# A change to a kernel

A Trainium2 kernel in raw Bass. Each change is traced through the code before it is run; then its result is given, and at the end why.

## The inputs

The reference program's inputs, by name, type and shape:

~~~text
x: float32 [32, 128, 128]
ctx_1024: float32 [32, 128, 128]
L0_xattn_Wi_w: float32 [8, 384]
L0_xattn_Wi_b: float32 [8]
L0_xattn_Wf_w: float32 [8, 384]
L0_xattn_Wf_b: float32 [8]
L0_xattn_gn_w: float32 [128]
L0_xattn_gn_b: float32 [128]
L0_ffn_gate_w: float32 [128, 8]
L0_ffn_w1: float32 [8, 128, 512]
L0_ffn_w2: float32 [8, 512, 128]
L1_xattn_w_q: float32 [128, 1024]
L1_xattn_w_k: float32 [128, 1024]
L1_xattn_w_v: float32 [128, 1024]
L1_xattn_w_o: float32 [1024, 128]
L1_ffn_Win: float32 [128, 64]
L1_ffn_bin_: float32 [64]
L1_ffn_W1: float32 [64, 16]
L1_ffn_b1: float32 [64, 16]
L1_ffn_W2: float32 [64, 16]
L1_ffn_b2: float32 [64]
L1_ffn_Wout: float32 [64, 128]
L1_ffn_bout: float32 [128]
~~~

## The kernel

This version passes the check below. Parts that the changes do not touch are left out, as marked.

~~~python
from contextlib import ExitStack
import concourse.bass as bass
from concourse import mybir
F32 = mybir.dt.float32
F32R = mybir.dt.float32r
BF16 = mybir.dt.bfloat16
U32 = mybir.dt.uint32
ALU = mybir.AluOpType
ACT = mybir.ActivationFunctionType
AX = mybir.AxisListType.X
P = 128
G = 4
T = G * P
H0, D0 = 8, 16
E0, F0 = 8, 512
FC = F0 // P
NU = E0 * FC
H1, D1 = 16, 64
HQ = 4
NK = (H1 // HQ) * G
MI = 8
ROW2 = 32
BIG = 1e30
UNIT_AT = [16, 18, 20, 22, 24, 26]
LAG = 3
HS_AT = {21: 0, 25: 1, 31: 2}
MLP_AT = 8
EPS = 1e-5
class Group:
    def __init__(self, base, off=0):
        self.base, self.off = base, off
    def count(self, per, n):
        return self.base * per + (self.off * per + n)
    def known(self):
        return isinstance(self.base, int)
    def shift(self, d):
        return Group(self.base, self.off + d)
class Signal:
    def __init__(self, sem, per):
        self.sem, self.per = sem, per
    def at(self, g, n=None):
        v = g.count(self.per, self.per if n is None else n)
        return max(v, 0) if isinstance(v, int) else v
class Chain:
    def __init__(self, signal, eng):
        self.s, self.eng = signal, eng
    def begin(self, g):
        self.g, self.n = g, 0
    def link(self, ins):
        self.n += 1
        ins.then_inc(self.s.sem, 1)
        self.eng.wait_ge(self.s.sem, self.s.at(self.g, self.n))
    def end(self):
        assert self.n == self.s.per, (self.n, self.s.per)
def build(nc, x, ctx_in, Wi_w, Wi_b, Wf_w, Wf_b, gn_w, gn_b, gate_w, w1, w2, w_q, w_k, w_v, w_o,
          Win, bin_, W1, b1, W2, b2, Wout, bout, out):
    NG = x.shape[0] // G
# ... lines 58 to 60 left out
    with ExitStack() as es:
        def sb(name, shape, dt=F32):
            return es.enter_context(nc.sbuf_tensor(name, shape, dt))
        def sig(name, per):
            return Signal(es.enter_context(nc.semaphore(name)), per)
        bank = [es.enter_context(nc.psum_tensor(f"bank{i}", [P, T], F32)) for i in range(8)]
        UP = bank[0:3]
        YB = bank[3:5]
        TB = bank[5]
        XB = bank[6]
        HB = bank[7]
        PTB = [XB, UP[2]]
        KB = [[UP[1], UP[0], UP[2], UP[0]]] + [[UP[1], UP[0], TB, UP[2]]] * 3
# ... lines 74 to 85 left out
        wgc = sb("wgc", [P, ROW2 * 2])
        gbias = sb("gbias", [ROW2 * 2, 1])
        gnw = sb("gnw", [P, P])
        gnb = sb("gnb", [P, P])
        wgate = sb("wgate", [P, E0])
        w1h, w1l = sb("w1h", [P, E0, F0], F32R), sb("w1l", [P, E0, F0], F32R)
        w2h, w2l = sb("w2h", [P, NU, P], F32R), sb("w2l", [P, NU, P], F32R)
        wqk_h, wqk_l = sb("wqk_h", [P, H1, P], F32R), sb("wqk_l", [P, H1, P], F32R)
        wvo_h, wvo_l = sb("wvo_h", [P, H1, P], F32R), sb("wvo_l", [P, H1, P], F32R)
        f_in = sb("f_in", [P, MI * P])
        f_bias = sb("f_bias", [P, MI])
        f_out = sb("f_out", [P, MI, P])
        f_last = sb("f_last", [P, P])
        x0, c0 = sb("x0", [P, G, P]), sb("c0", [P, G, P])
        xh = sb("xh", [P, G, P])
        xhT, cT = sb("xhT", [P, G, P]), sb("cT", [P, G, P])
        caug = sb("caug", [P, G, H0, D0 + 1])
        irow, frow = sb("irow", [H0, T]), sb("frow", [H0, T])
        trow = sb("trow", [H0, T])
        acat = sb("acat", [P, T])
        mhl = sb("mhl", [ROW2 * 2, G, P], F32R)
        acol, emd = sb("acol", [P, G, H0]), sb("emd", [P, G, H0])
        work = sb("work", [P, 5632])
        qm = work[:, 0:2048].rearrange("p (n h i) -> p n h i", n=2, h=H0)
        ex = work[:, 2048:3072].rearrange("p (n h i) -> p n h i", n=2, h=4)
        pr = work[:, 3072:4608].rearrange("p (n h i) -> p n h i", n=3, h=HQ)
        pts = work[:, 4608:5632].rearrange("p (n h i) -> p n h i", n=2, h=HQ)
        hs = sb("hs", [P, G * H0, D0 + 1])
        hn = sb("hn", [P, G * H0, D0])
        hq = work[:, 2048:2560].rearrange("p (r d) -> p r d", d=D0)
        sm = sb("sm", [P, 8, 32])
        stats = [sm[:, 6:8, :].rearrange("p a r -> p (a r)")[:, 6 * G * i:6 * G * i + 6 * G].rearrange("p (b s) -> p b s", s=6)
                 for i in range(2)]
        mv = [sb(f"mv{i}", [P, G, 2]) for i in range(4)]
        rstd = [sb(f"rstd{i}", [P, 32 if i == 4 else G]) for i in range(5)]
        x1, x2, x3 = sb("x1", [P, G, P]), sb("x2", [P, G, P]), sb("x3", [P, G, P])
        xh2T = sb("xh2T", [P, G, P])
        x2h, x2l = sb("x2h", [P, T], F32R), sb("x2l", [P, T], F32R)
        logit = sb("logit", [P, G, E0])
        top = sb("top", [P, G, 8])
        topi = sb("topi", [P, G, 8], U32)
        topf = sb("topf", [P, G, 2])
        pe12 = sb("pe12", [P, 4, G])
        comb = sb("comb", [P, 3, G, E0])
        chl = sb("chl", [ROW2 * 2, T], F32R)
        cb = sb("cb", [P, 2, T])
        yacc = sb("yacc", [P, G, P])
        ytmp = sb("ytmp", [P, 2, T])
        uh = sb("uh", [P, HQ, T], F32R)
        ul = sb("ul", [P, HQ, T], F32R)
        cA = sb("cA", [P, G, P])
        cTh, cTl = sb("cTh", [P, G, P], F32R), sb("cTl", [P, G, P], F32R)
        xg = sb("xg", [P, G, P])
        x3h, x3l = sb("x3h", [P, G, P], F32R), sb("x3l", [P, G, P], F32R)
        vv = [cb[:, 0, :], cb[:, 1, :], ytmp[:, 0, :], ytmp[:, 1, :]]
        pm = sb("pm", [P, 3, 3, HQ])
        xh4T = work[:, 3072:3584]
        fh = work[:, 4608:5632].rearrange("p (n t) -> p n t", n=2)
        res = sb("res", [P, G, P])
        x3b = res
        gate_in = es.enter_context(nc.semaphore("gate_in"))
        affine_in = es.enter_context(nc.semaphore("affine_in"))
        set_pool = es.enter_context(nc.semaphore("set_pool"))
        blank = es.enter_context(nc.semaphore("blank"))
        stage_in = [es.enter_context(nc.semaphore(f"stage_in{i}")) for i in range(6)]
        stage_hi = es.enter_context(nc.semaphore("stage_hi"))
        stage_lo = es.enter_context(nc.semaphore("stage_lo"))
        qk_in = es.enter_context(nc.semaphore("qk_in"))
        vo_in = es.enter_context(nc.semaphore("vo_in"))
        dve_first = es.enter_context(nc.semaphore("dve_first"))
        gates_folded = es.enter_context(nc.semaphore("gates_folded"))
        fold_in = es.enter_context(nc.semaphore("fold_in"))
        set_pe = es.enter_context(nc.semaphore("set_pe"))
        set_act = es.enter_context(nc.semaphore("set_act"))
        set_dve = es.enter_context(nc.semaphore("set_dve"))
        ffn_in = es.enter_context(nc.semaphore("ffn_in"))
        ffn_fold = es.enter_context(nc.semaphore("ffn_fold"))
        ffn_pe = es.enter_context(nc.semaphore("ffn_pe"))
        zeroed = es.enter_context(nc.semaphore("zeroed"))
# ... lines 165 to 192 left out
        ca_turned, cth_ready, ctl_ready = sig("ca_turned", 1), sig("cth_ready", 1), sig("ctl_ready", 1)
        xh3_ready, xh3_turned = sig("xh3_ready", 1), sig("xh3_turned", 1)
        x3h_ready, x3l_ready = sig("x3h_ready", 1), sig("x3l_ready", 1)
        u_done, uh_ready, ul_ready = sig("u_done", H1), sig("uh_ready", H1), sig("ul_ready", H1)
        v_done, v_ready = sig("v_done", NK), sig("v_ready", NK)
        a_done, a_max, p_exp = sig("a_done", NK), sig("a_max", NK), sig("p_exp", NK)
        r_ready, p_ready = sig("r_ready", NK), sig("p_ready", NK)
        pt_done, pts_ready, pv_done = sig("pt_done", NK), sig("pts_ready", NK), sig("pv_done", NK)
        x3_ready, x3b_ready = sig("x3_ready", 1), sig("x3b_ready", 1)
        xh4_ready, xh4_turned, xh4T_ready = sig("xh4_ready", 1), sig("xh4_turned", 1), sig("xh4T_ready", 1)
        fu_done, fh_ready, fd_done = sig("fu_done", MI), sig("fh_ready", MI), sig("fd_done", MI)
        res_ready = sig("res_ready", 1)
        selw = ytmp[0:ROW2 * 2, :, :].rearrange("p a (h i) -> p (a h) i", i=P)
        w1row = x1[:, :, :].rearrange("p b d -> p (b d)"), x2[:, :, :].rearrange("p b d -> p (b d)")
        yrow = yacc[:, :, :].rearrange("p b d -> p (b d)")
        win_s, wout_s, b2_rep = yrow[:, 0:64], yrow[0:64, 64:192], yrow[0:64, 192:320]
        bout_row, b2_col = yrow[:, 320:448], yrow[0:64, 448:449]
        bin_c, w1_c, b1_c, w2_c = (logit[:, i, :] for i in range(4))
        wT = work[:, 2048:4096]
# ... lines 212 to 215 left out
        JB = [YB[0], YB[1], UP[2], HB]
# ... lines 217 to 219 left out
        def joined(t, q):
            return t[:, :, :].rearrange("p (i two) d -> p two i d", two=2)[:, q % 2, 4 * (q // 2):4 * (q // 2) + 4]
        def expert_part(e, w1_, w2_):
            if e % 2 == 0:
                return w1_[:, e // 2, :]
            return w2_[:, FC * (e // 2):FC * (e // 2) + FC, :].rearrange("p c d -> p (c d)")
        block = es.enter_context(nc.Block())
        def pick(v, g):
            if g.known():
                return v[g.base + g.off]
            return v[bass.ds(g.base + g.off, 1)].rearrange("o s b d -> (o s) b d")
        def load(sp, signal, dst, src, g):
            sp.dma_start(dst[:, :, :], pick(src, g)).then_inc(signal.sem, 16)
        def store(sp, g):
            sp.dma_start(pick(out_g, g), res[:, :, :]).then_inc(stored.sem, 16)
        def run(body, prologue, epilogue, eng):
            prologue()
            body(Group(0), True, False)
            with eng.Fori(1, NG - 1) as g:
                body(Group(g), True, True)
            body(Group(NG - 1), False, True)
            epilogue(Group(NG - 1))
# ... lines 242 to 284 left out
            def finish(g):
                sp.wait_ge(res_ready.sem, res_ready.at(g))
                store(sp, g)
            def body(g, more, prev):
                if more:
                    sp.wait_ge(x1_ready.sem, x1_ready.at(g))
                    load(sp, x_in, x0, x_g, g.shift(1))
                    sp.wait_ge(caug_ready.sem, caug_ready.at(g))
                    sp.wait_ge(c_turned.sem, c_turned.at(g))
                    load(sp, c_in, c0, c_g, g.shift(1))
                sp.wait_ge(ca_turned.sem, ca_turned.at(g.shift(-1)))
                load(sp, ca_in, cA, c_g, g)
                if prev:
                    finish(g.shift(-1))
# ... lines 299 to 327 left out
            def rsqrt(i, g, var):
                n = var.shape[-1]
                r = rstd[i][:, 0:n]
                pool.wait_ge(ln_var[i].sem, ln_var[i].at(g))
                gp.tensor_tensor(r, var, eps_col[:, 0:n], ALU.add).then_inc(pool_ln[i].sem, 1)
                pool.wait_ge(pool_ln[i].sem, pool_ln[i].at(g))
                gp.tensor_tensor(r, r, neg_half[:, 0:n], ALU.pow).then_inc(ln_rstd[i].sem, 1)
            def masked_queries(g, b):
                if b == 0:
                    pool.wait_ge(xhT_ready.sem, xhT_ready.at(g))
                if b >= 2:
                    pool.wait_ge(s_done.sem, s_done.at(g, 2 * (b - 2) + 2))
                else:
                    pool.wait_ge(s_done.sem, s_done.at(g.shift(-1)))
                gp.tensor_tensor(qm[:, b % 2], xhT[:, b, :].unsqueeze(1).to_broadcast([P, H0, P]),
                                 headmask[:, :].unsqueeze(2).to_broadcast([P, H0, P]),
                                 ALU.mult).then_inc(qm_ready.sem, 1)
            def head_rstd(g, part):
                if part == 0:
                    pool.wait_ge(ln_var[4].sem, ln_var[4].at(g))
                    gp.tensor_tensor(rstd[4][:], sm[:, 5, :], eps_col[:], ALU.add).then_inc(pool_ln[4].sem, 1)
                    pool.wait_ge(pool_ln[4].sem, pool_ln[4].at(g))
                r = rstd[4][:, 8 * part:8 * part + 8]
                gp.tensor_tensor(r, r, neg_half[:, 0:8], ALU.pow).then_inc(ln_rstd[4].sem, 1)
            hb = hn[:].rearrange("p (b h) d -> p b (h d)", b=G)
            row = lambda t: t[:, :].unsqueeze(1).to_broadcast([P, G, P])
            def affine(g):
                pool.wait_ge(hn_scaled.sem, hn_scaled.at(g.shift(-1)))
                gp.tensor_tensor(hb, hb, row(gnw), ALU.mult).then_inc(pool_gn.sem, 1)
                pool.wait_ge(pool_gn.sem, pool_gn.at(g.shift(-1), 1))
                gp.tensor_tensor(hb, hb, row(gnb), ALU.add).then_inc(pool_gn.sem, 1)
            def residual0(g):
                pool.wait_ge(pool_gn.sem, pool_gn.at(g.shift(-1), 2))
                pool.wait_ge(x2_ready.sem, x2_ready.at(g.shift(-1)))
                gp.tensor_tensor(x1[:], hb, x0[:], ALU.add).then_inc(x1_ready.sem, 1)
            def expert_sum(g, e):
                pool.wait_ge(ymul.sem, ymul.at(g, e + 1))
                if e >= 2:
                    pool.wait_ge(yadd.sem, yadd.at(g, e - 1))
                gp.tensor_tensor(yacc[:, :, :].rearrange("p b d -> p (b d)"),
                                 yacc[:, :, :].rearrange("p b d -> p (b d)"), ytmp[:, e % 2, :],
                                 ALU.add).then_inc(yadd.sem, 1)
            def experts(g, more):
                n = g.shift(1)
                if more:
                    rsqrt(0, n, mv[0][:, :, 1])
                    masked_queries(n, 0)
                expert_sum(g, 1)
                if more:
                    masked_queries(n, 1)
                for e in range(2, E0 - 1):
                    expert_sum(g, e)
                    if more and e in (3, 4):
                        masked_queries(n, e - 1)
# ... lines 382 to 404 left out
            def body(g, more, prev):
                experts(g, more)
                attention(g, more)
            def prologue():
                g = Group(0)
                rsqrt(0, g, mv[0][:, :, 1])
                pool.wait_ge(set_pe, n_joined(2, 3))
                for b in range(G):
                    masked_queries(g, b)
                for part in range(4):
                    head_rstd(g, part)
                rsqrt(1, g, mv[1][:, :, 1])
            run(body, prologue, lambda g: None, pool)
        @block.scalar
        def _(act):
            sc = nc.scalar
            act.preload_act_table_set("natural_log_exp_and_others")
            def turned_weights(w, half):
                act.wait_ge(set_pe, n_turned(w, half))
                dst = wT[:, 1024 * (w % 2) + 512 * half:1024 * (w % 2) + 512 * half + 512]
                sc.activation(dst, UP[half][:, :], ACT.Copy).then_inc(set_act, 1)
            def joined_high(w, q):
                act.wait_ge(set_pe, n_joined(w, q))
                sc.activation(joined(wqk_h if w == 1 else wvo_h, q), JB[q][:, :].rearrange("p (i d) -> p i d", i=4),
                              ACT.Copy, scale=D1 ** -0.5 if w == 1 else 1.0).then_inc(set_act, 1)
            def expert_high(e):
                act.wait_ge(stage_in[e % 6], 16 * (e // 6 + 1))
                sc.activation(expert_part(e, w1h, w2h), stage[e % 6], ACT.Copy).then_inc(stage_hi, 1)
            flat = lambda t: t[:].rearrange("p b d -> p (b d)")
            def queries(g):
                act.wait_ge(xh1_turned.sem, xh1_turned.at(g))
                act.wait_ge(s_done.sem, s_done.at(g.shift(-1)))
                sc.activation(flat(xhT), TB[:, :], ACT.Copy).then_inc(xhT_ready.sem, 1)
            def contexts(g):
                act.wait_ge(c_turned.sem, c_turned.at(g))
                act.wait_ge(h_done.sem, h_done.at(g.shift(-1)))
                sc.activation(flat(cT), TB[:, :], ACT.Copy).then_inc(cT_ready.sem, 1)
                sc.activation(caug[:, :, :, 0:D0], c0[:, :, :].rearrange("p b (h d) -> p b h d", h=H0),
                              ACT.Copy).then_inc(caug_ready.sem, 1)
            def gates(g):
                act.wait_ge(gates_done.sem, gates_done.at(g))
                act.wait_ge(dve_rows.sem, dve_rows.at(g.shift(-1)))
                sc.activation(frow[:], TB[ROW2:ROW2 + H0, :], ACT.Identity,
                              bias=gbias[ROW2:ROW2 + H0, :]).then_inc(act_gates.sem, 1)
                sc.activation(irow[:], TB[0:H0, :], ACT.Identity, bias=gbias[0:H0, :]).then_inc(gates_read.sem, 1)
            def softplus(g):
                act.wait_ge(act_gates.sem, act_gates.at(g, 1))
                sc.activation(trow[:], frow[:], ACT.Abs).then_inc(act_gates.sem, 1)
                act.wait_ge(act_gates.sem, act_gates.at(g, 2))
                sc.activation(trow[:], trow[:], ACT.Exp, scale=-1.0).then_inc(act_gates.sem, 1)
                act.wait_ge(act_gates.sem, act_gates.at(g, 3))
                sc.activation(trow[:], trow[:], ACT.Ln, bias=1.0).then_inc(softplus_ready.sem, 1)
            def columns(g):
                act.wait_ge(acat_turned.sem, acat_turned.at(g))
                act.wait_ge(x1_ready.sem, x1_ready.at(g.shift(-1)))
                tb = TB[:, :].rearrange("p (b r) -> p b r", b=G)
                sc.activation(acol[:], tb[:, :, 0:H0], ACT.Copy)
                sc.activation(emd[:], tb[:, :, ROW2:ROW2 + H0], ACT.Exp, scale=-1.0).then_inc(acol_ready.sem, 1)
            def decayed(g, k):
                act.wait_ge(e_added.sem, e_added.at(g, k + 1))
                sc.activation(ex[:, k % 2], ex[:, k % 2], ACT.Exp).then_inc(e_exp.sem, 1)
            def head_outputs(g, b):
                act.wait_ge(h_done.sem, h_done.at(g, 2 * b + 2))
                sc.activation(hs[:, H0 * b:H0 * b + H0, :].rearrange("p h d -> p (h d)"),
                              HB[:, 0:H0 * (D0 + 1)], ACT.Copy).then_inc(hs_ready.sem, 1)
            def tokens2(g):
                act.wait_ge(xh2_turned.sem, xh2_turned.at(g))
                sc.activation(flat(xh2T), TB[:, :], ACT.Copy).then_inc(xh2T_ready.sem, 1)
            def logits(g):
                act.wait_ge(logits_done.sem, logits_done.at(g))
                sc.activation(logit[:].rearrange("p b e -> p (b e)"), TB[:, 0:G * E0], ACT.Copy).then_inc(logits_read.sem, 1)
            def top_weight(g):
                act.wait_ge(top_diff.sem, top_diff.at(g))
                sc.activation(pe12[:, 1, :], pe12[:, 0, :], ACT.Exp).then_inc(top_exp.sem, 1)
            def tokens4(g):
                act.wait_ge(xh4_turned.sem, xh4_turned.at(g))
                sc.activation(xh4T, TB[:, :], ACT.Copy).then_inc(xh4T_ready.sem, 1)
            def mlp_inner(g, c, bank=XB):
                act.wait_ge(fu_done.sem, fu_done.at(g, c + 1))
                if c >= 2:
                    act.wait_ge(fd_done.sem, fd_done.at(g, c - 1))
                sc.activation(fh[:, c % 2, :], bank[:, :], ACT.Relu,
                              bias=f_bias[:, c:c + 1]).then_inc(fh_ready.sem, 1)
            def inner_high(g, u):
                act.wait_ge(up_done.sem, up_done.at(g, u + 1))
                if u >= 4:
                    act.wait_ge(down_done.sem, down_done.at(g, u - 3))
                sc.activation(uh[:, u % 4, :], UP[u % 3][:, :], ACT.Relu).then_inc(hh_ready.sem, 1)
            def experts(g, more, prev):
                n, p = g.shift(1), g.shift(-1)
                for u in range(NU):
# ... lines 496 to 498 left out
                    if u % FC == 1:
# ... lines 500 to 502 left out
                        else:
                            act.wait_ge(ymul.sem, ymul.at(g.shift(-1)))
                        sc.activation(cb[:, e % 2, :], TB[:, :], ACT.Copy).then_inc(cb_ready.sem, 1)
                    if prev:
                        if u == 7:
# ... lines 508 to 527 left out
                    if u == 30:
                        act.wait_ge(ca_turned.sem, ca_turned.at(g))
                        sc.activation(flat(cTh), TB[:, :], ACT.Copy).then_inc(cth_ready.sem, 1)
            def attention(g, more):
                n = g.shift(1)
                def key_side(h):
                    act.wait_ge(u_done.sem, u_done.at(g, h + 1))
                    sc.activation(uh[:, h % HQ, :], KB[h // HQ][h % HQ][:, :], ACT.Copy).then_inc(uh_ready.sem, 1)
                def exponentials(k):
                    act.wait_ge(a_max.sem, a_max.at(g, k + 1))
                    if k >= 3:
                        act.wait_ge(pt_done.sem, pt_done.at(g, k - 2))
                    for i in range(HQ):
                        last = sc.activation(pr[:, k % 3, i, :], YB[k % 2][:, P * i:P * i + P], ACT.Exp,
                                             bias=pm[:, k % 3, 0, i:i + 1], accum_out=pm[:, k % 3, 1, i:i + 1])
                    last.then_inc(p_exp.sem, 1)
                def turned(k):
                    act.wait_ge(pt_done.sem, pt_done.at(g, k + 1))
                    if k >= 2:
                        act.wait_ge(pv_done.sem, pv_done.at(g, k - 1))
                    sc.activation(pts[:, k % 2].rearrange("p h i -> p (h i)"), PTB[k % 2][:, :],
                                  ACT.Copy).then_inc(pts_ready.sem, 1)
                def values(k):
                    act.wait_ge(v_done.sem, v_done.at(g, k + 1))
                    sc.activation(vv[k % 4], UP[1][:, :],
                                  ACT.Copy).then_inc(v_ready.sem, 1)
# ... lines 554 to 581 left out
            def body(g, more, prev):
                experts(g, more, prev)
                attention(g, more)
# ... lines 585 to 618 left out
            def epilogue(g):
                tokens4(g)
                for c in range(MI):
                    mlp_inner(g, c, (XB, UP[0])[c % 2])
            run(body, prologue, epilogue, act)
        @block.vector
        def _(dve):
# ... lines 626 to 628 left out
            def joined_low(w, q):
                dve.wait_ge(set_act, n_joined(w, q))
                hi, lo = (wqk_h, wqk_l) if w == 1 else (wvo_h, wvo_l)
                v.scalar_tensor_tensor(joined(lo, q), JB[q][:, :].rearrange("p (i d) -> p i d", i=4),
                                       D1 ** -0.5 if w == 1 else 1.0, joined(hi, q),
                                       ALU.mult, ALU.subtract).then_inc(set_dve, 1)
            def expert_low(e):
                dve.wait_ge(stage_hi, e + 1)
                v.tensor_tensor(expert_part(e, w1l, w2l), stage[e % 6], expert_part(e, w1h, w2h),
                                ALU.subtract).then_inc(stage_lo, 1)
            def fold_mlp():
                dve.wait_ge(ffn_in, 16 * 25)
                v.tensor_copy(b2_rep, b2_col.to_broadcast([64, P])).then_inc(ffn_fold, 1)
                v.tensor_tensor(bin_c, bin_c, w1_c, ALU.mult).then_inc(ffn_fold, 1)
                for n in range(2):
                    v.tensor_tensor(f_in[:, 512 * n:512 * n + 512].rearrange("p (m i) -> p m i", i=16),
                                    win_s[:, 32 * n:32 * n + 32].unsqueeze(2).to_broadcast([P, 32, 16]),
                                    w1row[n].rearrange("p (m i) -> p m i", i=16), ALU.mult)
                v.tensor_tensor(f_out[:], f_out[:], w2_c.unsqueeze(2).to_broadcast([P, MI, P]), ALU.mult)
                dve.wait_ge(ffn_fold, 2)
                v.tensor_tensor(f_bias[:], bin_c, b1_c, ALU.add).then_inc(ffn_fold, 1)
            flat = lambda t: t[:].rearrange("p b d -> p (b d)")
            def moments(i, g, src):
                ch = ln_chain[i]
                ch.begin(g)
                for b in range(G):
                    last = v.bn_stats(stats[i % 2][:, b, :], src[:, b, :])
                ch.link(last)
                v.memset(spare[:, :], 0.0)
                for b in range(G):
                    last = v.bn_aggr(mv[i][:, b, :], stats[i % 2][:, b, :])
                last.then_inc(ln_var[i].sem, 1)
            def normalise(i, g, src, dst, ready):
                dve.wait_ge(ln_rstd[i].sem, ln_rstd[i].at(g))
                for b in range(G):
                    last = v.tensor_scalar(dst[:, b, :], src[:, b, :], mv[i][:, b, 0:1],
                                           rstd[i][:, b:b + 1], ALU.subtract, ALU.mult)
                last.then_inc(ready.sem, 1)
            def moments0(g):
                dve.wait_ge(x_in.sem, x_in.at(g))
                moments(0, g, x0)
            def normalise0(g):
                dve.wait_ge(xh2_turned.sem, xh2_turned.at(g.shift(-1)))
                normalise(0, g, x0, xh, xh1_ready)
            def gate_rows(g, part):
# ... lines 674 to 679 left out
                elif part == 1:
                    rows.link(v.tensor_tensor(acat[0:H0, :], irow[:], frow[:], ALU.subtract))
                    rows.link(v.tensor_tensor_scan(trow[:], drop[:], acat[0:H0, :], 0.0, ALU.add, ALU.max))
                    v.tensor_tensor(acat[ROW2:ROW2 + H0, :], frow[:], trow[:], ALU.add).then_inc(acat_ready.sem, 1)
                else:
                    dve.wait_ge(d_done.sem, d_done.at(g.shift(-1)))
# ... lines 686 to 689 left out
                    rows.end()
            def decay(g, k, bank=XB):
                b, hf = k // 2, k % 2
                if k == 0:
                    dve.wait_ge(acol_ready.sem, acol_ready.at(g))
                dve.wait_ge(d_done.sem, d_done.at(g, k + 1))
                dve.wait_ge(h_done.sem, h_done.at(g, k - 1))
                v.tensor_tensor(ex[:, k % 2], bank[:, :].rearrange("p (h i) -> p h i", h=4),
                                acol[:, b, 4 * hf:4 * hf + 4].unsqueeze(2).to_broadcast([P, 4, P]),
                                ALU.add).then_inc(e_added.sem, 1)
            def weigh(g, k, bank=XB):
                dve.wait_ge(s_done.sem, s_done.at(g, k + 1))
                dve.wait_ge(e_exp.sem, e_exp.at(g, k + 1))
                v.tensor_tensor(ex[:, k % 2], bank[:, :].rearrange("p (h i) -> p h i", h=4),
                                ex[:, k % 2], ALU.mult).then_inc(c_done.sem, 1)
            def head_norm(g, part):
                R = G * H0
# ... lines 707 to 739 left out
            def moments1(g):
                dve.wait_ge(x1_ready.sem, x1_ready.at(g))
                moments(1, g, x1)
            def normalise1(g):
                dve.wait_ge(xh1_turned.sem, xh1_turned.at(g))
                normalise(1, g, x1, xh, xh2_ready)
            def split_tokens(g):
                dve.wait_ge(xh2T_ready.sem, xh2T_ready.at(g))
                dve.wait_ge(up_done.sem, up_done.at(g.shift(-1)))
                v.tensor_copy(x2h[:], flat(xh2T)).then_inc(dve_split.sem, 1)
                dve.wait_ge(dve_split.sem, dve_split.at(g))
                v.tensor_tensor(x2l[:], flat(xh2T), x2h[:], ALU.subtract).then_inc(x2hl_ready.sem, 1)
            def choose(g, part):
                wide2 = lambda ap: ap.unsqueeze(2).to_broadcast([P, G, E0])
                if part == 0:
# ... lines 755 to 760 left out
                    v.memset(spare[:, :], 0.0)
                    v.tensor_tensor(pe12[:, 0, :], top[:, :, 1], top[:, :, 0], ALU.subtract).then_inc(top_diff.sem, 1)
                    for b in range(G):
                        last = v.max_index(topi[:, b, :], top[:, b, :], logit[:, b, :])
# ... lines 765 to 768 left out
                else:
# ... lines 770 to 776 left out
                    dve.wait_ge(comb_turned.sem, comb_turned.at(g.shift(-1)))
                    v.tensor_tensor(comb[:, 2], comb[:, 0], comb[:, 1], ALU.add).then_inc(comb_ready.sem, 1)
            def expert_rows(g):
                dve.wait_ge(comb_turned.sem, comb_turned.at(g))
                dve.wait_ge(cb_done.sem, cb_done.at(g.shift(-1)))
                v.tensor_copy(chl[0:E0, :], TB[0:E0, :]).then_inc(dve_chl.sem, 1)
                dve.wait_ge(dve_chl.sem, dve_chl.at(g))
                v.tensor_tensor(chl[ROW2:ROW2 + E0, :], TB[0:E0, :], chl[0:E0, :],
                                ALU.subtract).then_inc(chl_ready.sem, 1)
            def residual3(g):
                dve.wait_ge(pv_done.sem, pv_done.at(g))
                v.tensor_tensor(flat(x3), HB[:, :], flat(x2), ALU.add).then_inc(x3_ready.sem, 1)
            def moments3(g):
                dve.wait_ge(x3_ready.sem, x3_ready.at(g))
                moments(3, g, x3)
            def normalise3(g):
                dve.wait_ge(xh3_turned.sem, xh3_turned.at(g))
                normalise(3, g, x3, xg, xh4_ready)
            def result(g):
                dve.wait_ge(fd_done.sem, fd_done.at(g))
                dve.wait_ge(x3b_ready.sem, x3b_ready.at(g))
                v.tensor_tensor(flat(res), HB[:, :], flat(x3b), ALU.add).then_inc(res_ready.sem, 1)
            def experts(g, more, prev):
                n, p = g.shift(1), g.shift(-1)
                def scale_out(e):
                    dve.wait_ge(down_done.sem, down_done.at(g, FC * e + FC))
                    dve.wait_ge(cb_ready.sem, cb_ready.at(g, e + 1))
                    if e == 0:
                        dve.wait_ge(y_turned.sem, y_turned.at(g.shift(-1)))
                        dst = flat(yacc)
                    else:
# ... lines 808 to 811 left out
                        dst = ytmp[:, e % 2, :]
                    v.tensor_tensor(dst, YB[e % 2][:, :], cb[:, e % 2, :], ALU.mult).then_inc(ymul.sem, 1)
                for u in range(NU):
                    dve.wait_ge(hh_ready.sem, hh_ready.at(g, u + 1))
                    v.scalar_tensor_tensor(ul[:, u % 4, :], UP[u % 3][:, :], 0.0, uh[:, u % 4, :],
                                           ALU.max, ALU.subtract).then_inc(hl_ready.sem, 1)
                    if u % FC == FC - 1 and u > FC:
                        scale_out(u // FC - 1)
                    if prev:
                        if u == 1:
                            residual3(p)
                        elif u == 2:
                            moments3(p)
                        elif u == 5:
                            normalise3(p)
                        elif u == MLP_AT + MI + 1:
                            result(p)
                    if more:
                        if u == 4:
                            moments0(n)
                        elif u == 6:
                            normalise0(n)
                        elif 12 <= u <= 14:
                            gate_rows(n, u - 12)
                        if u - 1 in UNIT_AT:
# ... lines 837 to 841 left out
                    if u == 30:
                        dve.wait_ge(cth_ready.sem, cth_ready.at(g))
                        v.tensor_tensor(flat(cTl), TB[:, :], flat(cTh), ALU.subtract).then_inc(ctl_ready.sem, 1)
                scale_out(E0 - 1)
                dve.wait_ge(ymul.sem, ymul.at(g))
                dve.wait_ge(yadd.sem, yadd.at(g, E0 - 2))
                v.tensor_tensor(flat(yacc), flat(yacc), ytmp[:, (E0 - 1) % 2, :], ALU.add).then_inc(yadd.sem, 1)
            def attention(g, more):
                n = g.shift(1)
                def key_side(h):
                    dve.wait_ge(uh_ready.sem, uh_ready.at(g, h + 1))
                    v.tensor_tensor(ul[:, h % HQ, :], KB[h // HQ][h % HQ][:, :], uh[:, h % HQ, :],
                                    ALU.subtract).then_inc(ul_ready.sem, 1)
                def row_max(k):
                    s = YB[k % 2][:, :].rearrange("p (h j) -> p h j", h=HQ)
                    dve.wait_ge(a_done.sem, a_done.at(g, k + 1))
                    if k >= 3:
                        dve.wait_ge(p_exp.sem, p_exp.at(g, k - 2))
                    v.reduce_max(pm[:, k % 3, 0, :], s, AX, negate=True).then_inc(a_max.sem, 1)
                def values(k):
                    dve.wait_ge(v_done.sem, v_done.at(g, k + 1))
                    if k >= 4:
                        dve.wait_ge(pv_done.sem, pv_done.at(g, k - 3))
                    v.tensor_copy(vv[k % 4], UP[1][:, :]).then_inc(v_ready.sem, 1)
                def row_scale(k):
                    dve.wait_ge(p_exp.sem, p_exp.at(g, k + 1))
                    v.reciprocal(pm[:, k % 3, 2, :], pm[:, k % 3, 1, :]).then_inc(r_ready.sem, 1)
# ... lines 869 to 872 left out
                dve.wait_ge(y_turned.sem, y_turned.at(g))
                v.tensor_tensor(flat(x2), TB[:, :], flat(x1), ALU.add).then_inc(x2_ready.sem, 1)
                dve.wait_ge(x2_ready.sem, x2_ready.at(g))
                moments(2, g, x2)
# ... lines 877 to 914 left out
            def body(g, more, prev):
                experts(g, more, prev)
                attention(g, more)
            def prologue():
# ... lines 919 to 931 left out
                dve.wait_ge(gate_in, 16 * 4)
                v.tensor_tensor(wg[:, P:2 * P], wg[:, P:2 * P], wg[:, 2 * P:3 * P], ALU.add).then_inc(gates_folded, 1)
                dve.wait_ge(set_pool, 4)
                v.tensor_copy(ident_bf[:], ident[:])
# ... lines 936 to 955 left out
                dve.wait_ge(ffn_pe, 1)
                v.tensor_tensor(f_last[:], UP[2][:, 0:P], bout_row, ALU.add).then_inc(ffn_fold, 1)
                dve.wait_ge(affine_in, 16 * 3)
                for b in range(G):
                    finish_heads(g, b)
                moments1(g)
                normalise1(g)
                split_tokens(g)
                choose(g, 0)
                choose(g, 1)
                expert_rows(g)
            def epilogue(g):
                residual3(g)
                moments3(g)
                normalise3(g)
                result(g)
            run(body, prologue, epilogue, dve)
        @block.tensor
        def _(pe):
            def split(o, lh, ll, rh, rl, start, stop):
                pe.matmul(o, lh, rh, start=start, stop=False)
                pe.matmul(o, lh, rl, start=False, stop=False)
                return pe.matmul(o, ll, rh, start=False, stop=stop)
            def turn(src, signal):
                for b in range(G):
                    last = pe.transpose(TB[:, P * b:P * b + P], src[:, b, :], ident[:])
                last.then_inc(signal.sem, 1)
            def turn_gates():
                pe.wait_ge(gates_folded, 1)
                pe.wait_ge(set_pool, 2)
                pe.transpose(TB[:, 0:64], wg[:, 0:P], ident[0:64, 0:64])
                pe.transpose(TB[:, 64:128], wg[:, P:2 * P], ident[0:64, 0:64]).then_inc(set_pe, 1)
            def turn_weights(w, half):
                if w < 2:
                    pe.wait_ge(qk_in, 16 * 2)
                else:
                    pe.wait_ge(vo_in, 16 * 3)
                if w:
                    pe.wait_ge(set_act, n_turned(w - 1, half))
                for i in range(4):
                    col = 512 * half + P * i
                    last = pe.transpose(UP[half][:, P * i:P * i + P], proj_s[w][:, col:col + P], ident[:])
                last.then_inc(set_pe, 1)
# ... lines 999 to 1015 left out
            def gates(g):
                pe.wait_ge(cT_ready.sem, cT_ready.at(g))
                pe.matmul(TB[0:64, :], wgx[:], flat(xhT), start=True, stop=False)
                pe.matmul(TB[0:64, :], wgc[:], flat(cT), start=False, stop=True).then_inc(gates_done.sem, 1)
            def turn_rows(g):
                pe.wait_ge(acat_ready.sem, acat_ready.at(g))
                for b in range(G):
                    last = pe.transpose(TB[:, P * b:P * b + P], acat[:, P * b:P * b + P], ident[:])
                last.then_inc(acat_turned.sem, 1)
            def decay(g, k, bank=XB):
                b, hf = k // 2, k % 2
                if k == 0:
                    pe.wait_ge(dve_rows.sem, dve_rows.at(g))
                pe.matmul(bank[:, :], ident_bf[:], causal[:, :].unsqueeze(1).to_broadcast([P, 4, P]),
                          start=True, stop=True)
                for i in range(4):
                    last = pe.matmul(bank[:, P * i:P * i + P], sel[:, 4 * hf + i, :], mhl[:, b, :],
                                     start=False, stop=True, skip_group_check=True)
                last.then_inc(d_done.sem, 1)
            def scores0(g, k, bank=XB):
                b, hf = k // 2, k % 2
                pe.wait_ge(qm_ready.sem, qm_ready.at(g, b + 1))
                pe.matmul(bank[:, :], cT[:, b, :], qm[:, b % 2, 4 * hf:4 * hf + 4, :].rearrange("p h i -> p (h i)"),
                          start=True, stop=True).then_inc(s_done.sem, 1)
            def decay_after(g, k):
                pe.wait_ge(c_done.sem, c_done.at(g, k))
                decay(g, k)
            def scores_after(g, k):
                pe.wait_ge(e_added.sem, e_added.at(g, k + 1))
                scores0(g, k)
            def outputs(g, k):
                b, hf = k // 2, k % 2
                pe.wait_ge(c_done.sem, c_done.at(g, k + 1))
                pe.wait_ge(caug_ready.sem, caug_ready.at(g))
                if hf == 0:
                    pe.wait_ge(hs_ready.sem, hs_ready.at(g, b))
                for i in range(4):
                    h = 4 * hf + i
                    last = pe.matmul(HB[:, h * (D0 + 1):(h + 1) * (D0 + 1)], ex[:, k % 2, i, :],
                                     caug[:, b, h, :], start=True, stop=True)
                last.then_inc(h_done.sem, 1)
            def logits(g):
                pe.wait_ge(xh2T_ready.sem, xh2T_ready.at(g))
                for b in range(G):
                    last = pe.matmul(TB[:, E0 * b:E0 * b + E0], xh2T[:, b, :], wgate[:], start=True, stop=True)
                last.then_inc(logits_done.sem, 1)
            def turn_choice(g):
                pe.wait_ge(logits_read.sem, logits_read.at(g))
                pe.wait_ge(comb_ready.sem, comb_ready.at(g))
                for b in range(G):
                    last = pe.transpose(TB[0:E0, P * b:P * b + P], comb[:, 2, b, :], ident[:])
                last.then_inc(comb_turned.sem, 1)
            def inner(g, c, bank=XB, alone=True):
                if c == 0:
                    pe.wait_ge(xh4T_ready.sem, xh4T_ready.at(g))
                elif alone:
                    pe.wait_ge(fh_ready.sem, fh_ready.at(g, c))
                pe.matmul(bank[:, :], f_in[:, P * c:P * c + P], xh4T, start=True,
                          stop=True).then_inc(fu_done.sem, 1)
            def outer(g, c):
                pe.wait_ge(fh_ready.sem, fh_ready.at(g, c + 1))
                for b in range(G):
                    last = pe.matmul(HB[:, P * b:P * b + P], fh[:, c % 2, P * b:P * b + P], f_out[:, c, :],
                                     start=(c == 0 and b == 0), stop=(c == MI - 1), skip_group_check=True)
                last.then_inc(fd_done.sem, 1)
            def up(g, u):
                e, c = u // FC, u % FC
                if u >= 3:
                    pe.wait_ge(hl_ready.sem, hl_ready.at(g, u - 2))
                cols = slice(P * c, P * c + P)
                split(UP[u % 3][:, :], w1h[:, e, cols], w1l[:, e, cols], x2h[:], x2l[:],
                      True, True).then_inc(up_done.sem, 1)
            def experts(g, more, prev):
                n, p = g.shift(1), g.shift(-1)
                def spread(e):
# ... lines 1091 to 1099 left out
                    elif more and e == 4:
                        pe.wait_ge(acol_ready.sem, acol_ready.at(n))
                    pe.matmul(TB[:, :], sel[:, e, :], chl[:, :], start=True, stop=True).then_inc(cb_done.sem, 1)
                def down(u):
                    e, c = u // FC, u % FC
                    pe.wait_ge(hl_ready.sem, hl_ready.at(g, u + 1))
                    if c == 0 and e >= 2:
                        pe.wait_ge(ymul.sem, ymul.at(g, e - 1))
                    split(YB[e % 2][:, :], w2h[:, u, :], w2l[:, u, :], uh[:, u % 4, :], ul[:, u % 4, :],
                          c == 0, c == FC - 1).then_inc(down_done.sem, 1)
                for u in range(NU + 3):
# ... lines 1111 to 1116 left out
                    if prev:
                        if u == 7:
                            pe.wait_ge(xh4_ready.sem, xh4_ready.at(p))
                            pe.wait_ge(cb_ready.sem, cb_ready.at(g, 2))
                            turn(xg, xh4_turned)
                        if MLP_AT <= u < MLP_AT + MI:
                            inner(p, u - MLP_AT)
                        if MLP_AT < u <= MLP_AT + MI:
                            outer(p, u - MLP_AT - 1)
                    if more:
                        if u == 8:
                            pe.wait_ge(xh1_ready.sem, xh1_ready.at(n))
                            if prev:
                                pe.wait_ge(xh4T_ready.sem, xh4T_ready.at(p))
                            else:
                                pe.wait_ge(cb_ready.sem, cb_ready.at(g, 2))
                            turn(xh, xh1_turned)
                        elif u == 9:
                            pe.wait_ge(c_in.sem, c_in.at(n))
                            pe.wait_ge(cb_ready.sem, cb_ready.at(g, 3))
                            turn(c0, c_turned)
                        elif u == 10:
                            gates(n)
# ... lines 1140 to 1160 left out
            def attention(g, more, prev):
                n = g.shift(1)
                def key_side(h):
                    if h == 0:
                        pe.wait_ge(ctl_ready.sem, ctl_ready.at(g))
                        pe.wait_ge(hl_ready.sem, hl_ready.at(g))
                    elif h == HQ - 1:
                        pe.wait_ge(ul_ready.sem, ul_ready.at(g, 2))
                    elif h >= HQ and h % HQ == 0:
                        pe.wait_ge(v_ready.sem, v_ready.at(g, h))
                    elif h >= HQ and h % HQ == HQ - 1:
                        pe.wait_ge(pts_ready.sem, pts_ready.at(g, h - 2 * HQ + 1))
                    split(KB[h // HQ][h % HQ][:, :], wqk_h[:, h, :], wqk_l[:, h, :], flat(cTh), flat(cTl),
                          True, True).then_inc(u_done.sem, 1)
                def scores(k):
                    q, b = k // G, k % G
# ... lines 1177 to 1187 left out
                def values(k):
                    q, b = k // G, k % G
                    if k:
                        pe.wait_ge(v_ready.sem, v_ready.at(g, k))
                    if k == 0:
                        pe.wait_ge(ul_ready.sem, ul_ready.at(g, 1))
                    elif k % HQ == 0:
                        pe.wait_ge(ul_ready.sem, ul_ready.at(g, k + 1))
                    cols = slice(HQ * q, HQ * q + HQ)
                    split(UP[1][:, :].rearrange("p (h j) -> p h j", h=HQ), cTh[:, b, :], cTl[:, b, :],
                          wvo_h[:, cols, :], wvo_l[:, cols, :], True, True).then_inc(v_done.sem, 1)
                def turn_probs(k):
                    pe.wait_ge(p_ready.sem, p_ready.at(g, k + 1))
                    if k >= 2:
                        pe.wait_ge(pts_ready.sem, pts_ready.at(g, k - 1))
                    if k % HQ == 1:
                        pe.wait_ge(ul_ready.sem, ul_ready.at(g, min(HQ * (k // HQ + 2), H1)))
                    for i in range(HQ):
                        last = pe.transpose(PTB[k % 2][:, P * i:P * i + P], pr[:, k % 3, i, :], ident[:])
                    last.then_inc(pt_done.sem, 1)
# ... lines 1208 to 1273 left out
            def body(g, more, prev):
                experts(g, more, prev)
                attention(g, more, prev)
# ... lines 1277 to 1320 left out
            def epilogue(g):
                pe.wait_ge(xh4_ready.sem, xh4_ready.at(g))
                turn(xg, xh4_turned)
                for c in range(MI + 1):
                    if c < MI:
                        if c >= 2:
                            pe.wait_ge(fh_ready.sem, fh_ready.at(g, c - 1))
                        inner(g, c, (XB, UP[0])[c % 2], alone=False)
                    if c >= 1:
                        outer(g, c - 1)
            run(body, prologue, epilogue, pe)
_INS = ['x', 'ctx_1024', 'L0_xattn_Wi_w', 'L0_xattn_Wi_b', 'L0_xattn_Wf_w', 'L0_xattn_Wf_b', 'L0_xattn_gn_w',
# ... lines 1333 to 1335 left out
def kernel(**inputs):
# ... lines 1337 to 1342 left out
    for name in _INS:
        a = _np.ascontiguousarray(inputs[name])
        arrays[f"in_{name}_dram"] = a
        args.append(nc.dram_tensor(f"in_{name}_dram", a.shape, _mybir.dt.from_np(a.dtype), kind="ExternalInput").ap())
    shape = arrays["in_x_dram"].shape
    args.append(nc.dram_tensor("out_0_dram", shape, _mybir.dt.float32, kind="ExternalOutput").ap())
# ... lines 1349 to 1352 left out
~~~

## The check

Each version is built for the chip and then run in the instruction-level simulator with its race detector on. The run must end, and the outputs must be finite and agree with the reference within bounds. A version can fail by a data race, a semaphore race, a deadlock, NaN or inf, wrong values, a read of memory that it has not written, or a refusal by the build. The simulator fills memory that was never written with NaN and refuses most reads of bytes that still belong to an earlier tile.

## Change 1, to the kernel above

~~~diff
--- before.py
+++ after.py
@@ -92,7 +92,7 @@
         w2h, w2l = sb("w2h", [P, NU, P], F32R), sb("w2l", [P, NU, P], F32R)
         wqk_h, wqk_l = sb("wqk_h", [P, H1, P], F32R), sb("wqk_l", [P, H1, P], F32R)
         wvo_h, wvo_l = sb("wvo_h", [P, H1, P], F32R), sb("wvo_l", [P, H1, P], F32R)
-        f_in = sb("f_in", [P, MI * P])
+        f_inh, f_inl = sb("f_inh", [P, MI * P], F32R), sb("f_inl", [P, MI * P], F32R)
         f_bias = sb("f_bias", [P, MI])
         f_out = sb("f_out", [P, MI, P])
         f_last = sb("f_last", [P, P])
@@ -111,7 +111,7 @@
         pr = work[:, 3072:4608].rearrange("p (n h i) -> p n h i", n=3, h=HQ)
         pts = work[:, 4608:5632].rearrange("p (n h i) -> p n h i", n=2, h=HQ)
         hs = sb("hs", [P, G * H0, D0 + 1])
-        hn = sb("hn", [P, G * H0, D0])
+        hn = work[:, 512:1024].rearrange("p (r d) -> p r d", d=D0)
         hq = work[:, 2048:2560].rearrange("p (r d) -> p r d", d=D0)
         sm = sb("sm", [P, 8, 32])
         stats = [sm[:, 6:8, :].rearrange("p a r -> p (a r)")[:, 6 * G * i:6 * G * i + 6 * G].rearrange("p (b s) -> p b s", s=6)
@@ -119,7 +119,7 @@
         mv = [sb(f"mv{i}", [P, G, 2]) for i in range(4)]
         rstd = [sb(f"rstd{i}", [P, 32 if i == 4 else G]) for i in range(5)]
         x1, x2, x3 = sb("x1", [P, G, P]), sb("x2", [P, G, P]), sb("x3", [P, G, P])
-        xh2T = sb("xh2T", [P, G, P])
+        xh2T = work[:, 0:512].rearrange("p (b d) -> p b d", b=G)
         x2h, x2l = sb("x2h", [P, T], F32R), sb("x2l", [P, T], F32R)
         logit = sb("logit", [P, G, E0])
         top = sb("top", [P, G, 8])
@@ -139,7 +139,7 @@
         x3h, x3l = sb("x3h", [P, G, P], F32R), sb("x3l", [P, G, P], F32R)
         vv = [cb[:, 0, :], cb[:, 1, :], ytmp[:, 0, :], ytmp[:, 1, :]]
         pm = sb("pm", [P, 3, 3, HQ])
-        xh4T = work[:, 3072:3584]
+        xh4h, xh4l = (t[:, :, :].rearrange("p b d -> p (b d)") for t in (x3h, x3l))
         fh = work[:, 4608:5632].rearrange("p (n t) -> p n t", n=2)
         res = sb("res", [P, G, P])
         x3b = res
@@ -199,7 +199,8 @@
         r_ready, p_ready = sig("r_ready", NK), sig("p_ready", NK)
         pt_done, pts_ready, pv_done = sig("pt_done", NK), sig("pts_ready", NK), sig("pv_done", NK)
         x3_ready, x3b_ready = sig("x3_ready", 1), sig("x3b_ready", 1)
-        xh4_ready, xh4_turned, xh4T_ready = sig("xh4_ready", 1), sig("xh4_turned", 1), sig("xh4T_ready", 1)
+        xh4_ready, xh4_turned, xh4h_ready = sig("xh4_ready", 1), sig("xh4_turned", 1), sig("xh4h_ready", 1)
+        xh4l_ready = sig("xh4l_ready", 1)
         fu_done, fh_ready, fd_done = sig("fu_done", MI), sig("fh_ready", MI), sig("fd_done", MI)
         res_ready = sig("res_ready", 1)
         selw = ytmp[0:ROW2 * 2, :, :].rearrange("p a (h i) -> p (a h) i", i=P)
@@ -478,7 +479,7 @@
                 sc.activation(pe12[:, 1, :], pe12[:, 0, :], ACT.Exp).then_inc(top_exp.sem, 1)
             def tokens4(g):
                 act.wait_ge(xh4_turned.sem, xh4_turned.at(g))
-                sc.activation(xh4T, TB[:, :], ACT.Copy).then_inc(xh4T_ready.sem, 1)
+                sc.activation(xh4h, TB[:, :], ACT.Copy).then_inc(xh4h_ready.sem, 1)
             def mlp_inner(g, c, bank=XB):
                 act.wait_ge(fu_done.sem, fu_done.at(g, c + 1))
                 if c >= 2:
@@ -641,12 +642,22 @@
                 v.tensor_copy(b2_rep, b2_col.to_broadcast([64, P])).then_inc(ffn_fold, 1)
                 v.tensor_tensor(bin_c, bin_c, w1_c, ALU.mult).then_inc(ffn_fold, 1)
                 for n in range(2):
-                    v.tensor_tensor(f_in[:, 512 * n:512 * n + 512].rearrange("p (m i) -> p m i", i=16),
-                                    win_s[:, 32 * n:32 * n + 32].unsqueeze(2).to_broadcast([P, 32, 16]),
-                                    w1row[n].rearrange("p (m i) -> p m i", i=16), ALU.mult)
+                    prod = w1row[n].rearrange("p (m i) -> p m i", i=16)
+                    last = v.tensor_tensor(prod, win_s[:, 32 * n:32 * n + 32].unsqueeze(2).to_broadcast([P, 32, 16]),
+                                           prod, ALU.mult)
+                last.then_inc(ffn_fold, 1)
                 v.tensor_tensor(f_out[:], f_out[:], w2_c.unsqueeze(2).to_broadcast([P, MI, P]), ALU.mult)
-                dve.wait_ge(ffn_fold, 2)
-                v.tensor_tensor(f_bias[:], bin_c, b1_c, ALU.add).then_inc(ffn_fold, 1)
+                dve.wait_ge(ffn_fold, 3)
+                v.tensor_tensor(f_bias[:], bin_c, b1_c, ALU.add)
+                for n in range(2):
+                    last = v.tensor_copy(f_inh[:, 512 * n:512 * n + 512], w1row[n])
+                last.then_inc(ffn_fold, 1)
+                dve.wait_ge(ffn_fold, 4)
+                for n in range(2):
+                    cols = slice(512 * n, 512 * n + 512)
+                    last = v.tensor_tensor(f_inl[:, cols], w1row[n], f_inh[:, cols], ALU.subtract)
+                last.then_inc(ffn_fold, 1)
+                dve.wait_ge(ffn_fold, 5)
             flat = lambda t: t[:].rearrange("p b d -> p (b d)")
             def moments(i, g, src):
                 ch = ln_chain[i]
@@ -792,6 +803,9 @@
             def normalise3(g):
                 dve.wait_ge(xh3_turned.sem, xh3_turned.at(g))
                 normalise(3, g, x3, xg, xh4_ready)
+            def tokens4(g):
+                dve.wait_ge(xh4h_ready.sem, xh4h_ready.at(g))
+                v.tensor_tensor(xh4l, TB[:, :], xh4h, ALU.subtract).then_inc(xh4l_ready.sem, 1)
             def result(g):
                 dve.wait_ge(fd_done.sem, fd_done.at(g))
                 dve.wait_ge(x3b_ready.sem, x3b_ready.at(g))
@@ -824,6 +838,8 @@
                             moments3(p)
                         elif u == 5:
                             normalise3(p)
+                        elif u == 7:
+                            tokens4(p)
                         elif u == MLP_AT + MI + 1:
                             result(p)
                     if more:
@@ -968,6 +984,7 @@
                 residual3(g)
                 moments3(g)
                 normalise3(g)
+                tokens4(g)
                 result(g)
             run(body, prologue, epilogue, dve)
         @block.tensor
@@ -1067,11 +1084,11 @@
                 last.then_inc(comb_turned.sem, 1)
             def inner(g, c, bank=XB, alone=True):
                 if c == 0:
-                    pe.wait_ge(xh4T_ready.sem, xh4T_ready.at(g))
+                    pe.wait_ge(xh4l_ready.sem, xh4l_ready.at(g))
                 elif alone:
                     pe.wait_ge(fh_ready.sem, fh_ready.at(g, c))
-                pe.matmul(bank[:, :], f_in[:, P * c:P * c + P], xh4T, start=True,
-                          stop=True).then_inc(fu_done.sem, 1)
+                cols = slice(P * c, P * c + P)
+                split(bank[:, :], f_inh[:, cols], f_inl[:, cols], xh4h, xh4l, True, True).then_inc(fu_done.sem, 1)
             def outer(g, c):
                 pe.wait_ge(fh_ready.sem, fh_ready.at(g, c + 1))
                 for b in range(G):
@@ -1127,7 +1144,7 @@
                         if u == 8:
                             pe.wait_ge(xh1_ready.sem, xh1_ready.at(n))
                             if prev:
-                                pe.wait_ge(xh4T_ready.sem, xh4T_ready.at(p))
+                                pe.wait_ge(xh4l_ready.sem, xh4l_ready.at(p))
                             else:
                                 pe.wait_ge(cb_ready.sem, cb_ready.at(g, 2))
                             turn(xh, xh1_turned)
~~~

### Trace

1. Inventory, in diff order.
 - `f_in` (F32, 1024 columns) becomes `f_inh` and `f_inl` (F32R, 1024 columns each).
 - `hn` becomes a view of `work[:, 512:1024]`.
 - `xh2T` becomes a view of `work[:, 0:512]`.
 - `xh4T` (`work[:, 3072:3584]`) becomes `xh4h`, `xh4l`, views of `x3h`, `x3l`.
 - `xh4T_ready` becomes `xh4h_ready`, and `xh4l_ready` is new.
 - ACT `tokens4` writes `xh4h`.
 - `fold_mlp` multiplies in place in `w1row`, then splits, and `ffn_fold` counts further.
 - DVE gains `tokens4`, at u == 7 and in the epilogue.
 - PE `inner` becomes a three-matmul `split` that waits on `xh4l_ready`; the u == 8 turn waits on it too.

2. Space. Per partition, `f_in` gives back 4096 bytes, `hn` 32·16·4 = 2048 and `xh2T` 4·128·4 = 2048. The two new tensors take 2·4096 = 8192. The net is zero. One semaphore is added.

3. Names and shapes. `work` is defined before `hn` and `xh2T`, and `x3h, x3l` stand just above the new `xh4h, xh4l` line. `hb` merges (h d) of 8·16 contiguous columns and `flat(xh2T)` merges 4·128 contiguous columns, so both views stay one run per partition. The generator unpacks two values. No printed use of `f_in`, `xh4T` or `xh4T_ready` remains.

4. `fold_mlp` counts. After the DMA wait, `b2_rep` makes 1, `bin_c` 2, the second product 3, the second `f_inh` copy 4, the second `f_inl` 5. `f_last` later makes 6. Does each wait cover its data? The Trainium skill's VectorE page warns that program order alone does not make a same-engine read after write safe. `dve.wait_ge(ffn_fold, 3)` stands before the copies read `w1row` and before `bin_c` is read. Wait 4 stands before `f_inh` is read. The n = 0 instruction precedes the counted n = 1 one on DVE's FIFO. In place, `prod` is read and written at identical addresses, with the broadcast factor in `yacc`, so no element is overwritten before its use.

5. `f_bias` lost its increment. Its reader is ACT's `mlp_inner`, first at u == 8 of group 1, or in the epilogue. It is issued on DVE ahead of the counted copies, and the reader comes after `fu_done`, hence after `xh4l_ready`, itself a much later DVE increment. PE reads `f_inh` and `f_inl` behind the same `xh4l_ready`. `w1row` is `x1` and `x2`; wait 5 finishes the reads before the DVE's later `finish_heads` and `moments1`. Waits on `ffn_fold` by other engines are in left-out lines. For 1 or 2 the meaning is unchanged.

6. `xh2T` against `qm`. `qm[:, 0]` is `work[:, 0:1024]`, slot 1 is 1024:2048, so both new views lie in slot 0. Does `tokens2(n)` overwrite queries still needed? Slot 0 holds b = 0 and b = 2; its last readers are scores k = 4, 5. `tokens2(n)` waits `xh2_turned(n)`, which follows `normalise1(n)` and `x1_ready(n)`, the sum over all normalised heads of n. That needs h outputs through k = 7, whose `weigh` waits `s_done.at(g, k + 1)`. The reads are over.

7. Next overwrite of `xh2T(g)`. `masked_queries(n, 0)` writes slot 0 in `experts(g)` after `xhT_ready(n)`. Could `logits(g)` or `split_tokens(g)` still be reading? `xhT_ready(n)` needs PE's `turn(xh, xh1_turned)`, at u == 8, behind `logits(g)` on PE, and `xh1_ready(n)`, incremented by DVE at u == 6, behind `split_tokens(g)` on that FIFO. At u = 6 DVE has also passed `hh_ready` counts from matmuls of `x2h`/`x2l`. Both reads are ordered before, for g = 0, a middle group, and NG-2 alike. The last group has `more` False and makes no further queries.

8. `hn` against `qm`. The write is in `head_norm`, left out. Could it come before slot 0's second filling (b = 2, at e == 3)? Printed lines: `head_rstd` waits one `ln_var[4].at(g)` and at part 0 takes all 32 columns of `sm[:, 5, :]`; `R = G * H0`; `hq` covers 32 rows and lies on `ex` slot 0, in use until outputs k = 6. The statistics therefore span all heads, after k = 7, though the exact line is unseen. Readers: `affine(n)` and `residual0(n)`, then `x1_ready`. SP loads `x0` only after `x1_ready(n)`, then `x_in`, `moments0`, `xh1_turned`, `xhT_ready` follow, and only then does Pool write slot 0 again. That chain is semaphores throughout, so Pool's missing barrier between cores does not enter.

9. The prologue for group 0: four `masked_queries`, units, `finish_heads`, `moments1`. `hn` and `xh2T` occupy disjoint halves of slot 0, so `tokens2(0)` does not touch `hn`. Whether `stage` or `proj_s` used these names is in left-out lines 212 to 215.

10. `xh4h` on `x3h`. ACT writes it for p after `xh4_turned(p)`; PE's `turn(xg)` waits `xh4_ready(p)`, which DVE makes after `residual3(p)` waited `pv_done.at(p)`, all 8·2 = 16 units. The attention matmuls reading `x3h(p)` precede that in PE order. The reverse: the last `inner(p, 7)` is at u = 15 of `experts(g)`; `x3h(g)` comes from `xh3_turned(g)` in `attention(g)`, a later PE turn. Both directions close.

11. TB now has two readers. ACT reads, increments `xh4h_ready`; DVE `tokens4` waits for it, so the reads do not collide in the bank. The next PE write with `more` is the u == 8 turn, behind `xh4l_ready.at(p)`. Without `more`, the next one is `spread(2)`. Its own waits are left out, but the u == 8 turn needs only `cb_ready.at(g, 2)` when `prev` is False, and u == 9 needs 3, which places `spread(2)` after the u == 8 `if prev` block, where `inner(p, 0)` already waits `xh4l_ready`.

12. Deadlock. At u = 7 DVE finishes `ul` 7, runs `scale_out(0)` (down_done 4, issued by PE at u = 6), then waits `xh4h_ready(p)`. PE at u = 7 needs `hl_ready` 5 for `up(7)` and 5 for `down(4)`, `xh4_ready(p)` from DVE u = 5, and `cb_ready` 2 from ACT u = 5: all earlier. ACT reaches its u == 7 branch after `up_done` 8 and `down_done` 4. No edge returns to DVE past u = 7. PE at u = 8 needs `hl_ready` 6. In the epilogue the order is turn, ACT, DVE `tokens4`, `inner(0)`; also acyclic.

13. The split matmul. All four operands are F32R SBUF tensors, output [128, 512] fp32 in one bank. `start` is set on the first of three only, `stop` on the last, which carries `fu_done`; MI = 8 increments per group stay 8. The three products drop only low·low. `f_inl` is the exact remainder and DVE takes `TB` minus `xh4h`, so values should stay within the check. In the epilogue c = 1 uses `UP[0]`; `alone=False` still waits on c == 0.

14. Weighing. No fault was found in the printed lines. The riskiest access is `hn` and `xh2T` inside `qm` slot 0; `pool.wait_ge(xhT_ready.sem, xhT_ready.at(g))` closes the next overwrite. Residual doubt is the unseen `head_norm` write and the staging lines. The forecast is a pass.

Verdict before the run: it passes the check (chance of passing: 80 in 100).

### Result

The version passed the check.

## Why change 1 passed

A near version failed with a data race:

~~~text
RaceCondition: Single-core race (core 0)
READ(logit) without proper synchronization with prior op WRITE(logit) which is DVE instruction #86, but this READ is only synchronized with DVE instructions through #83.
Prior Instruction I-2061 : DVE TensorTensor out=[dt.float32@logit_set:[[32, 128], [1, 8]]] in=[dt.float32@logit_set:[[32, 128], [1, 8]], dt.float32@logit_set+8:[[32, 128], [1, 8]]] op=AluOpType.mult  update:S[ffn_fold]++1
Current Instruction I-2065 : DVE TensorTensor out=[dt.float32@f_bias_set:[[8, 128], [1, 8]]] in=[dt.float32@logit_set:[[32, 128], [1, 8]], dt.float32@logit_set+16:[[32, 128], [1, 8]]] op=AluOpType.add 
~~~

From that version to this one:

~~~diff
--- before.py
+++ after.py
@@ -648,6 +648,6 @@
                 last.then_inc(ffn_fold, 1)
                 v.tensor_tensor(f_out[:], f_out[:], w2_c.unsqueeze(2).to_broadcast([P, MI, P]), ALU.mult)
+                dve.wait_ge(ffn_fold, 3)
                 v.tensor_tensor(f_bias[:], bin_c, b1_c, ALU.add)
-                dve.wait_ge(ffn_fold, 3)
                 for n in range(2):
                     last = v.tensor_copy(f_inh[:, 512 * n:512 * n + 512], w1row[n])
~~~

The place that could most easily break is `fold_mlp`, where this change adds a chain of dependent DVE instructions on one queue. `bin_c` is multiplied in place and increments `ffn_fold` to 2; the two products land in `w1row` and the second raises it to 3. `dve.wait_ge(ffn_fold, 3)` stands before both the `f_bias` add, which reads `bin_c`, and the `f_inh` copies, which read `w1row`.

The near version put that wait after the add. Its message names exactly this pair: I-2061, `op=AluOpType.mult` on `logit_set` with `update:S[ffn_fold]++1`, and I-2065, the add into `f_bias_set`, "only synchronized with DVE instructions through #83" where #86 was needed. Moving the wait up one line is the whole difference.

The rule comes from the message and the skill: the Trainium skill's VectorE page says DVE order does not make a same-engine read after write safe, and that a semaphore does. In the kernel before the change `dve.wait_ge(ffn_fold, 2)` protected the same add.

Waits for 4 and 5 cover `f_inh` before the subtraction and `f_inl` before the function ends. The next overwrite of `xh2T`, by the queries in `qm` slot 0, is closed by `xhT_ready`, which follows `xh1_turned`, behind `logits(g)` on PE and, through `xh1_ready(n)`, behind `split_tokens(g)` on DVE.

The trace in hindsight. Step 4 decided it: it takes `dve.wait_ge(ffn_fold, 3)` as standing before `bin_c` is read, the line the near version lacked there. Its counts 1 to 6 recount correctly.

Step 11 infers from the printed waits on `cb_ready` 2 and 3 that `spread(2)` follows the u == 7 turn; its own lines are left out, and nothing printed shows the step false. Step 10 factors wrongly in "8·2 = 16": `NK` is `(H1 // HQ) * G`, which is 4·4 = 16; its total and its conclusion stand.

Steps 8 and 9 rest on left-out lines (`head_norm`, the staging views), and step 8 says so. The simulator pass settles both doubts for the simulated run, not for the chip. Step 14 ranked the `qm` overlap above the `fold_mlp` waits.

To carry over. When a change adds dependent VectorE instructions to a setup chain, recount the semaphore and check that each wait stands before the first instruction that reads the counted result, not merely before a later one.
